# A change to a kernel

A Trainium2 kernel in Tile for eight cores. Each change is traced through the code before it is run; then its result is given, and at the end why.

## The inputs

From the reference program:

~~~python
kernel_name = 'mk_perceiver_d1_seqx_r2_e166c1'
~~~

The reference program's inputs, by name, type and shape, before any split over the cores:

~~~text
x: bfloat16 [4, 128, 512]
ctx_1024: bfloat16 [4, 2048, 512]
L0_xattn_Wq: bfloat16 [512, 512]
L0_xattn_bq: bfloat16 [512]
L0_xattn_Wk: bfloat16 [512, 512]
L0_xattn_bk: bfloat16 [512]
L0_xattn_Wv: bfloat16 [512, 512]
L0_xattn_bv: bfloat16 [512]
L0_xattn_Wo: bfloat16 [512, 512]
L0_xattn_bo: bfloat16 [512]
L0_attn_w_qkv: bfloat16 [1536, 512]
L0_attn_b_qkv: bfloat16 [1536]
L0_ffn_Wr: bfloat16 [512, 8]
L0_ffn_br: bfloat16 [8]
L0_ffn_W1: bfloat16 [8, 512, 1024]
L0_ffn_b1: bfloat16 [8, 1024]
L0_ffn_W2: bfloat16 [8, 1024, 512]
L0_ffn_b2: bfloat16 [8, 512]
~~~

## The kernel

This version passes the check below.

~~~python
import contextlib
import concourse.bass as bass
from concourse import mybir
from concourse.masks import make_identity
from concourse.kernels.custom_comms.operand import get_peer_info
from concourse.libnrt import PhysicalAddress
from concourse.replica_groups import get_hbm_peer, logical_to_physical_core_id
BF = mybir.dt.bfloat16
FH = mybir.dt.float16
F32 = mybir.dt.float32
I32 = mybir.dt.int32
ALU = mybir.AluOpType
ACTF = mybir.ActivationFunctionType
AX = mybir.AxisListType
ET = mybir.EngineType
EPS = 1e-5
ISQ = 1.0 / (32.0 ** 0.5)
ALL8 = ("core_a", "core_b", "hbm")
G8 = [list(range(8))]
ZHI, ZLO = 1e30, 1e-30
def input_shard_spec():
    return {
        "x": (("core_a", "core_b"), None, None),
        "ctx_1024": (("core_a", "core_b"), "hbm", None),
        "L0_ffn_W1": (ALL8, None, None),
        "L0_ffn_W2": (ALL8, None, None),
        "L0_ffn_b1": (ALL8, None),
    }
def kernel(tc, ins, outs):
    nc = tc.nc
    out = outs[0]
    x, ctx = ins["x"], ins["ctx_1024"]
    with contextlib.ExitStack() as es:
        sb = es.enter_context(tc.sbuf_pool(name="sb", bufs=1))
        wk = es.enter_context(tc.sbuf_pool(name="wk", bufs=3))
        ps = es.enter_context(tc.psum_pool(name="ps", bufs=1))
        def T(shape, dt, name):
            return sb.tile(shape, dt, name=name)
        def W(shape, dt):
            return ps.tile(shape, dt, name="w", tag="w", bufs=3)
        def B(tag, shape, dt):
            return ps.tile(shape, dt, name=tag, tag=tag)
        pid_s = nc.sync.partition_id()
        pid_v = nc.vector.partition_id()
        pid_a = nc.scalar.partition_id()
        wz = T([128, 512], BF, "wz")
        nc.vector.memset(wz[:], 0.0)
        onesq = T([128, 128], BF, "onesq")
        nc.vector.memset(onesq[:], 1.0)
        idb = T([128, 128], BF, "idb")
        make_identity(nc, idb[:])
        mhalf = T([128, 1], F32, "mhalf")
        nc.gpsimd.memset(mhalf[:], -0.5)
        iot = T([64, 8], F32, "iot")
        nc.gpsimd.iota(iot[:], pattern=[[1, 8]], base=0, channel_multiplier=0, allow_small_or_imprecise_dtypes=True)
        idh = T([128, 128], FH, "idh")
        nc.gpsimd.tensor_copy(idh[:], idb[:])
        idf = T([128, 128], F32, "idf")
        nc.gpsimd.tensor_copy(idf[:], idb[:])
        brow = T([128, 3, 512], BF, "brow")
        nc.gpsimd.memset(brow[:], 0.0)
        oE = T([128, 3, 512], BF, "oE")
        nc.gpsimd.memset(oE[:], 0.0)
        oL = T([16, 8, 512], BF, "oL")
        pre = T([128, 1], BF, "pre")
        nc.scalar.activation(pre[:], wz[:, 0:1], ACTF.Exp)
        def warm(n, w=512):
            pw = W([128, 512], F32)
            for _ in range(n):
                nc.tensor.matmul(pw[:, 0:w], wz[:, 0:128], wz[:, 0:w], start=True, stop=True)
        x_sb = T([128, 512], BF, "x_sb")
        cx = T([128, 8, 512], BF, "cx")
        wq = T([128, 4, 512], BF, "wq")
        wkk = T([128, 4, 512], BF, "wkk")
        wv = T([128, 4, 512], BF, "wv")
        wo = T([128, 4, 512], BF, "wo")
        wqn = T([128, 12, 512], BF, "wqn")
        xo = T([128, 512], BF, "xo")
        w1 = T([128, 4, 1024], BF, "w1")
        w2 = T([128, 8, 512], BF, "w2")
        wr = T([128, 4, 8], BF, "wr")
        rows = T([1, 3080], BF, "rows")
        bvb = T([128, 512], BF, "bvb")
        b2a = T([128, 512], BF, "b2a")
        nc.gpsimd.memset(b2a[:], 0.0)
        brb = T([64, 8], BF, "brb")
        GT = T([128, 64], BF, "GT")
        nc.gpsimd.memset(GT[:], 0.0)
        def kpn(w):
            return w.rearrange("(k p) n -> p k n", p=128)
        def ctl(eng, a, b):
            eng.dma_start(out=cx[:, a:b, :], in_=ctx[0, 128 * a:128 * b, :].rearrange("(t p) d -> p t d", p=128))
        nrow = {}
        def ldrow(eng, nm, src, o):
            eng.dma_start(out=rows[:, o:o + src.shape[-1]], in_=src)
            nrow[nm] = o
        ctl(nc.sync, 0, 2)
        nc.sync.dma_start(out=x_sb[:], in_=x[0])
        nc.sync.dma_start(out=wkk[:], in_=kpn(ins["L0_xattn_Wk"]))
        ldrow(nc.sync, "bk", ins["L0_xattn_bk"][:].unsqueeze(0), 0)
        nc.sync.dma_start(out=wq[:], in_=kpn(ins["L0_xattn_Wq"]))
        ctl(nc.sync, 2, 4)
        ldrow(nc.sync, "bq", ins["L0_xattn_bq"][:].unsqueeze(0), 512)
        nc.sync.dma_start(out=wv[:], in_=kpn(ins["L0_xattn_Wv"]))
        nc.sync.dma_start(out=bvb[:], in_=ins["L0_xattn_bv"][:].unsqueeze(0).broadcast_to([128, 512]))
        ctl(nc.sync, 4, 6)
        ctl(nc.sync, 6, 8)
        nc.sync.dma_start(out=wqn[:], in_=ins["L0_attn_w_qkv"].rearrange("(o p) d -> p o d", p=128))
        nc.sync.dma_start(out=wo[:], in_=kpn(ins["L0_xattn_Wo"]))
        jj = pid_s % 2
        nc.sync.dma_start(out=xo[0:64, :], in_=x[0, bass.ds(jj * 64, 64), :])
        nc.sync.dma_start(out=xo[64:128, :], in_=x[0].rearrange("(h j q) d -> j q h d", h=16, j=2)[bass.ds(jj, 1)])
        nc.sync.dma_start(out=brow[0:1, 0, :], in_=ins["L0_xattn_bo"][:].unsqueeze(0))
        nc.sync.dma_start(out=brow[0:1, 2, :], in_=ins["L0_xattn_bv"][:].unsqueeze(0))
        nc.sync.dma_start(out=brow[0:1, 1, :], in_=ins["L0_attn_b_qkv"][1024:1536].unsqueeze(0))
        nc.sync.dma_start(out=b2a[0:8, :], in_=ins["L0_ffn_b2"][:, :])
        ldrow(nc.sync, "bqk", ins["L0_attn_b_qkv"][0:1024].unsqueeze(0), 1024)
        ldrow(nc.sync, "b1", ins["L0_ffn_b1"][:], 2048)
        nc.sync.dma_start(out=brb[:], in_=ins["L0_ffn_br"][:].unsqueeze(0).broadcast_to([64, 8]))
        nc.sync.dma_start(out=w1[:], in_=kpn(ins["L0_ffn_W1"][0]))
        nc.sync.dma_start(out=w2[:], in_=kpn(ins["L0_ffn_W2"][0]))
        nc.sync.dma_start(out=wr[:], in_=kpn(ins["L0_ffn_Wr"]))
        def row(nm, a, n):
            o = nrow[nm]
            return rows[:, o + a:o + a + n]
        def cols(nm, n, name):
            t = T([128, n], F32, name)
            pb = W([128, n], F32)
            for c in range(n):
                nc.tensor.matmul(pb[:, c:c + 1], row(nm, 128 * c, 128), onesq[0:1, 0:1], start=True, stop=True)
            nc.scalar.copy(t[:], pb[:])
            return t
        def ln(srcs, n, dst, o=0, mid=None):
            w = 512 // len(srcs)
            st = wk.tile([128, 2, 6], F32, name="st")[o:o + n]
            mv = wk.tile([128, 2], F32, name="mv")[o:o + n]
            rs = wk.tile([128, 1], F32, name="rs")[o:o + n]
            ve = wk.tile([128, 1], F32, name="ve")[o:o + n]
            for i, src in enumerate(srcs):
                nc.vector.bn_stats(st[:, i, :], src)
            nc.vector.bn_aggr(mv, st[:, 0:len(srcs), :])
            nc.vector.tensor_scalar(ve, mv[:, 1:2], EPS, None, op0=ALU.add)
            nc.gpsimd.tensor_tensor(rs, ve, mhalf[o:o + n, :], op=ALU.pow)
            if mid:
                mid()
            if len(srcs) == 2:
                nm = wk.tile([128, 1], F32, name="nm")[o:o + n]
                nc.vector.scalar_tensor_tensor(nm, mv[:, 0:1], -1.0, rs, op0=ALU.mult, op1=ALU.mult)
                nc.scalar.activation(dst[1], srcs[1], ACTF.Identity, scale=rs, bias=nm)
            nc.vector.tensor_scalar(dst[0], srcs[0], mv[:, 0:1], rs, op0=ALU.subtract, op1=ALU.mult)
            return mv[:, 0:1], rs
        xn = T([128, 512], FH, "xn")
        xnT = T([128, 4, 128], FH, "xnT")
        qT = T([128, 4, 128], FH, "qT")
        cT = T([128, 4, 1024], BF, "cT")
        kT = T([128, 4, 1024], BF, "kT")
        Z = T([128, 7, 4, 4], F32, "Z")
        Z7 = T([128, 18], F32, "Z7")
        pv = B("pv", [128, 4, 128], F32)
        wT = T([128, 4, 1536], BF, "wT")
        def trans(i):
            p = W([128, 4, 128], BF)
            for k in range(4):
                nc.tensor.transpose(p[:, k, :], cx[:, i, k * 128:(k + 1) * 128], idb[:])
            (nc.scalar.copy if i == 0 else nc.vector.tensor_copy)(cT[:, :, i * 128:(i + 1) * 128], p[:])
        def wtrans(o, eng=None, tag=None):
            p = B(tag, [128, 4, 128], BF) if tag else W([128, 4, 128], BF)
            for k in range(4):
                nc.tensor.transpose(p[:, k, :], wqn[:, o, k * 128:(k + 1) * 128], idb[:])
            (nc.vector.tensor_copy if eng else nc.scalar.copy)(wT[:, :, o * 128:(o + 1) * 128], p[:])
        def kproj(t0, n, c, dve=False):
            p = W([128, n * 128], F32)
            sl = slice(t0 * 128, (t0 + n) * 128)
            for k in range(4):
                nc.tensor.matmul(p[:], wkk[:, k, c * 128:(c + 1) * 128], cT[:, k, sl], start=(k == 0), stop=(k == 3))
            if dve:
                nc.vector.tensor_scalar(kT[:, c, sl], p[:], bkc[:, c:c + 1], None, op0=ALU.add)
            else:
                nc.scalar.activation(kT[:, c, sl], p[:], ACTF.Identity, bias=bkc[:, c:c + 1])
        def scores(kt, exact=False):
            scs = [B(f"sc{r}", [128, 4, 128], F32) if r > 1 or not exact else W([128, 4, 128], F32) for r in range(4)]
            for c, r in [(c, 2 * h + r) for h in range(2) for c in range(4) for r in range(2)]:
                    nc.tensor.matmul(scs[r][:, c, :], kt[32 * r:32 * r + 32, c, :], qT[32 * r:32 * r + 32, c, :], start=True, stop=True)
            return scs
        def vproj(ct, bias=False):
            p = W([128, 512], F32)
            if bias:
                nc.tensor.matmul(p[:], onesq[:], brow[:, 2, :], start=True, stop=False)
            for k in range(4):
                nc.tensor.matmul(p[:], ct[:, k, :], wv[:, k, :], start=(k == 0 and not bias), stop=(k == 3))
            return p
        def add1(E, t1, a, b):
            nc.vector.tensor_tensor(t1[:, a:b], E[:, a:b, :, 0:64], E[:, a:b, :, 64:128], op=ALU.add)
        def add2(t1, t2, eng=nc.vector):
            eng.tensor_tensor(t2[:], t1[:, :, :, 0:32], t1[:, :, :, 32:64], op=ALU.add)
        def zred(t2, z):
            nc.vector.tensor_reduce(z, t2[:], axis=AX.X, op=ALU.add)
        def vbias(p):
            vb = wk.tile([128, 512], BF, name="vb", bufs=4)
            nc.vector.tensor_tensor(vb[:], p[:], bvb[:], op=ALU.add)
            return vb
        def vscale(vb, z, last=False):
            rz = wk.tile([128, 4, 4], F32, name="rz")
            nc.vector.reciprocal(rz[:], z)
            vs = wk.tile([128, 4, 4, 32], BF, name="vs", bufs=4)
            eng = nc.vector if last else nc.gpsimd
            eng.tensor_tensor(vs[:], vb[:].rearrange("p (c r d) -> p c r d", c=4, r=4), rz[:].rearrange("p r c -> p c r").unsqueeze(3).broadcast_to([128, 4, 4, 32]), op=ALU.mult)
            return vs
        def pvm(E, vs, first, last):
            for c in range(4):
                for r in range(4):
                    nc.tensor.matmul(pv[32 * r:32 * r + 32, c, :], vs[:, c, r, :], E[:, r, c, :], start=(first and c == 0), stop=last, tile_position=(0, 32 * r), skip_group_check=True)
        aS = T([128, 2, 4, 128], BF, "aS")
        aO = T([128, 2, 4, 128], BF, "aO")
        aR = T([128, 2, 4, 128], BF, "aR")
        def evac(dst, ja, jv):
            for z in range(2):
                pvr = pv[:].rearrange("p c (h j q) -> p c h j q", j=2, q=4)
                d1 = dst[:, z, :, 0:64]
                d2 = dst[:, z, :, 64:128].rearrange("p c (q h) -> p c h q", q=4)
                if z == 0:
                    nc.scalar.copy(d1, pv[:, :, bass.ds(ja * 64, 64)])
                    nc.scalar.copy(d2, pvr[:, :, :, bass.ds(ja, 1), :].rearrange("p c h j q -> p c h (j q)"))
                else:
                    nc.vector.tensor_tensor(d1, pv[:, :, bass.ds(jv * 64, 64)], dst[:, 0, :, 0:64], op=ALU.subtract)
                    nc.vector.tensor_tensor(d2, pvr[:, :, :, bass.ds(jv, 1), :].rearrange("p c h j q -> p c h (j q)"), dst[:, 0, :, 64:128].rearrange("p c (q h) -> p c h q", q=4), op=ALU.subtract)
        PEQ = {ET.PE, ET.DVE, ET.Activation}
        with tc.manual_schedule(engines=PEQ):
            warm(9)
            trans(0)
            def mid():
                trans(1)
            bkc = cols("bk", 4, "bkc")
            ln([x_sb[:]], 128, [xn[:]], mid=mid)
            for c in range(4):
                kproj(0, 2, c)
            pt = W([128, 4, 128], FH)
            for k in range(4):
                nc.tensor.transpose(pt[:, k, :], xn[:, k * 128:(k + 1) * 128], idh[:])
            nc.vector.tensor_copy(xnT[:], pt[:])
            trans(2)
            trans(3)
            bqc = cols("bq", 4, "bqc")
            pq = W([128, 4, 128], F32)
            for c in range(4):
                for k in range(4):
                    nc.tensor.matmul(pq[:, c, :], wq[:, k, c * 128:(c + 1) * 128], xnT[:, k, :], start=(k == 0), stop=(k == 3))
            nc.vector.tensor_tensor(qT[:], pq[:], bqc[:].unsqueeze(2).broadcast_to([128, 4, 128]), op=ALU.add)
            kproj(2, 2, 0)
            kproj(2, 2, 1)
            VA = 5
            Es, t2s, ps_, vbs, vss = {}, {}, {}, {}, {}
            def zof(i):
                return Z[:, i] if i < 7 else Z7[:, 1:17].rearrange("p (a b) -> p a b", a=4)
            def sc(i):
                E = Es[i] = wk.tile([128, 4, 4, 128], BF, name="E", bufs=6)
                scs = scores(kT[:, :, i * 128:(i + 1) * 128])
                for r in range(4):
                    nc.scalar.activation(E[:, r], scs[r][:], ACTF.Exp, scale=ISQ)
            def vp(i):
                ps_[i] = vproj(cT[:, :, i * 128:(i + 1) * 128], bias=(i >= VA))
                if i >= VA:
                    vbs[i] = wk.tile([128, 512], BF, name="vb", bufs=4)
                    nc.scalar.copy(vbs[i][:], ps_[i][:])
            def dv(i):
                t1 = wk.tile([128, 4, 4, 64], BF, name="t1")
                t2 = t2s[i] = wk.tile([128, 4, 4, 32], BF, name="t2")
                if i < 7:
                    add1(Es[i], t1, 0, 4)
                else:
                    add1(Es[i], t1, 0, 2)
                if i:
                    zred(t2s[i - 1], zof(i - 1))
                if i == 7:
                    add1(Es[i], t1, 2, 4)
                    nc.vector.tensor_reduce(Z7[:, 0:1], Z[:].rearrange("p a b c -> p (a b c)"), axis=AX.X, op=ALU.min)
                add2(t1, t2, nc.vector if i == 7 else nc.gpsimd)
                if i:
                    vss[i - 1] = vscale(vbs[i - 1], zof(i - 1))
                if i < VA:
                    vbs[i] = vbias(ps_[i])
            def PV(i):
                pvm(Es[i], vss[i], first=(i == 0), last=(i == 7))
            sc(0)
            kproj(2, 2, 2, True)
            kproj(2, 2, 3, True)
            trans(4)
            trans(5)
            sc(1)
            trans(6)
            trans(7)
            vp(0)
            dv(0)
            kproj(4, 4, 0)
            sc(2)
            kproj(4, 4, 1)
            vp(1)
            dv(1)
            sc(3)
            pj = T([64, 3], F32, "pj")
            nc.vector.tensor_copy(pj[:, 0:1], iot[:, bass.ds(pid_v, 1)])
            nc.vector.tensor_copy(pj[:, 1:2], iot[:, bass.ds(pid_v % 2, 1)])
            nc.vector.tensor_copy(pj[:, 2:3], iot[:, bass.ds((pid_v + 1) % 2, 1)])
            kproj(4, 4, 2)
            kproj(4, 4, 3)
            vp(2)
            dv(2)
            sc(4)
            pja = T([64, 2], F32, "pja")
            nc.scalar.copy(pja[:, 0:1], iot[:, bass.ds(pid_a % 2, 1)])
            nc.scalar.copy(pja[:, 1:2], iot[:, bass.ds((pid_a + 1) % 2, 1)])
            PV(0)
            vp(3)
            dv(3)
            sc(5)
            PV(1)
            vp(4)
            dv(4)
            sc(6)
            PV(2)
            vp(5)
            dv(5)
            sc(7)
            PV(3)
            vp(6)
            dv(6)
            PV(4)
            vp(7)
            dv(7)
            PV(5)
            for o, tag in ((0, "sc2"), (1, "sc3"), (2, None)):
                wtrans(o, 0, tag)
            nc.vector.tensor_reduce(Z7[:, 17:18], Z[:].rearrange("p a b c -> p (a b c)"), axis=AX.X, op=ALU.max)
            zred(t2s[7], zof(7))
            PV(6)
            wtrans(3)
            vss[7] = vscale(vbs[7], zof(7), last=True)
            zz = T([128, 2], F32, "zz")
            nc.vector.tensor_reduce(zz[:, 0:1], Z7[:, 1:18], axis=AX.X, op=ALU.max)
            nc.vector.tensor_reduce(zz[:, 1:2], Z7[:, 0:17], axis=AX.X, op=ALU.min)
            zb = T([128, 1], F32, "zb")
            nc.vector.tensor_scalar(zb[:], zz[:, 0:1], ZHI, None, op0=ALU.is_gt)
            bad = T([128, 1], BF, "bad")
            nc.vector.scalar_tensor_tensor(bad[:], zz[:, 1:2], ZLO, zb[:], op0=ALU.is_lt, op1=ALU.add)
            PV(7)
            pf = W([1, 1], F32)
            nc.tensor.matmul(pf[:], bad[:], onesq[:, 0:1], start=True, stop=True)
            fl = T([1, 1], I32, "fl")
            nc.vector.tensor_scalar(fl[:], pf[:], 0.5, None, op0=ALU.is_gt)
            evac(aS, (pid_a + 1) % 2, (pid_v + 1) % 2)
            X1a = B("sc0", [128, 256], F32)
            X1b = B("sc1", [128, 256], F32)
            for X, n0 in ((X1a, 0), (X1b, 256)):
                nc.tensor.matmul(X[:], idb[:], xo[:, n0:n0 + 256], start=True, stop=False, skip_group_check=True)
                nc.tensor.matmul(X[:], onesq[:], brow[:, 0, n0:n0 + 256], start=False, stop=False, skip_group_check=True)
            warm(3)
        wrf = T([128, 4, 8], F32, "wrf")
        nc.gpsimd.tensor_copy(wrf[:], wr[:])
        sel = T([128, 4, 4, 16], BF, "sel")
        nc.gpsimd.memset(sel[:], 0.0)
        flv = nc.values_load(fl[0:1, 0:1], engines=(ET.PE, ET.DVE, ET.Activation, ET.Pool, ET.SP), min_val=0, max_val=1)
        with tc.If(flv != 0):
            nc.tensor.matmul(pv[:].rearrange("p a b -> p (a b)"), wz[:, 0:128], wz[:], start=True, stop=False, skip_group_check=True)
            with tc.For_i(0, 8) as i:
                kS = wk.tile([128, 4, 128], BF, name="kS", bufs=1)
                cS = wk.tile([128, 4, 128], BF, name="cS", bufs=1)
                nc.vector.tensor_copy(kS[:], kT[:, :, bass.ds(i * 128, 128)])
                nc.vector.tensor_copy(cS[:], cT[:, :, bass.ds(i * 128, 128)])
                scs = scores(kS, exact=True)
                E = wk.tile([128, 4, 4, 128], BF, name="E", bufs=6)
                for r in range(4):
                    m = wk.tile([128, 4], F32, name="smax")
                    d = wk.tile([128, 4, 128], F32, name="sdif", bufs=1)
                    nc.vector.tensor_reduce(m[:], scs[r][:], axis=AX.X, op=ALU.max)
                    nc.vector.tensor_tensor(d[:], scs[r][:], m[:].unsqueeze(2).broadcast_to([128, 4, 128]), op=ALU.subtract)
                    nc.scalar.activation(E[:, r], d[:], ACTF.Exp, scale=ISQ)
                p = vproj(cS)
                zx = wk.tile([128, 4, 4], F32, name="zx")
                t1 = wk.tile([128, 4, 4, 64], BF, name="t1")
                t2 = wk.tile([128, 4, 4, 32], BF, name="t2")
                add1(E, t1, 0, 4)
                add2(t1, t2)
                zred(t2, zx[:])
                pvm(E, vscale(vbias(p), zx[:]), False, False)
            evac(aS, (pid_a + 1) % 2, (pid_v + 1) % 2)
            evac(aO, pid_a % 2, pid_v % 2)
        with tc.collective(replica_groups=G8, shared_outs=[aR[:]], sems=1, alternate_barrier_sems=True) as cc:
            (sem,) = cc.sems
            for arm in tc.SwitchCoreId([ET.Pool], n=128):
                peer = get_hbm_peer(arm.pa)
                cc.remote_dma(aR[:], aS[:], remote_sem=sem, pid=peer.peer_pid, routing_id=peer.peer_routing_id, dma_engine_mask=peer.peer_dma_mask)
            cc.wait_inc(sem, 16, acquire=[aR[:]])
        with tc.manual_schedule(engines={ET.PE, ET.DVE, ET.Activation}):
            evac(aO, pid_a % 2, pid_v % 2)
            bqkc = cols("bqk", 8, "bqkc")
            wtrans(4, 1, "sc2")
            wtrans(5, 1, "sc3")
            for src, z, X, n0 in [(aO, 0, X1a, 0), (aO, 0, X1b, 256), (aO, 1, X1a, 0), (aO, 1, X1b, 256), (aR, 0, X1a, 0), (aR, 1, X1a, 0), (aR, 0, X1b, 256), (aR, 1, X1b, 256)]:
                        for c in range(4):
                            nc.tensor.matmul(X[:], src[:, z, c, :], wo[:, c, n0:n0 + 256], start=False, stop=(src is aR and z == 1 and c == 3), skip_group_check=True)
            def mid():
                for o, eng, tag in ((6, 0, "sc2"), (9, 1, "sc3"), (7, 0, None), (10, 1, None), (8, 0, "pv")):
                    wtrans(o, eng, tag)
            h1a = T([64, 256], BF, "h1a")
            h1b = T([64, 256], BF, "h1b")
            ln([X1a[0:64, :], X1b[0:64, :]], 64, [h1a[:], h1b[:]], mid=mid)
            warm(2)
            hT = T([128, 4, 64], BF, "hT")
            p = W([128, 4, 64], BF)
            for k in range(4):
                nc.tensor.transpose(p[:, k, :], (h1a, h1b)[k // 2][:, (k % 2) * 128:(k % 2) * 128 + 128], idb[0:64, 0:64])
            nc.vector.tensor_copy(hT[:], p[:])
            warm(2)
            qk2 = [T([128, 2, 2, 64], BF, f"qk2{hf}") for hf in range(2)]
            for hf in range(2):
                p = W([128, 2, 2, 64], F32)
                for qk in range(2):
                    for c2 in range(2):
                        o = 4 * qk + 2 * hf + c2
                        for k in range(4):
                            nc.tensor.matmul(p[:, qk, c2, :], wT[:, k, o * 128:(o + 1) * 128], hT[:, k, :], start=(k == 0), stop=(k == 3))
                nc.vector.tensor_tensor(qk2[hf][:], p[:], bqkc[:].rearrange("p (q f c) -> p f q c", q=2, f=2)[:, hf].unsqueeze(3).broadcast_to([128, 2, 2, 64]), op=ALU.add)
            wtrans(11, 0, "sc2")
            warm(1)
            Ps = []
            for r in range(4):
                sc = W([128, 2, 64], F32) if r == 1 else B(("pv", "", "sc2", "sc3")[r], [128, 2, 64], F32)
                for c in range(4):
                    half = c % 2
                    nc.tensor.matmul(sc[64 * half:64 * half + 64, c // 2, :], qk2[c // 2][32 * r:32 * r + 32, 0, c % 2, :], qk2[c // 2][32 * r:32 * r + 32, 1, c % 2, :], start=True, stop=True, tile_position=(32 * r, 64 * half), skip_group_check=True)
                m2 = wk.tile([128, 2], F32, name="m2", bufs=4)
                P = wk.tile([128, 2, 64], BF, name="P", bufs=4)
                nc.vector.tensor_reduce(m2[:], sc[:], axis=AX.X, op=ALU.max)
                nm2 = wk.tile([128, 2], F32, name="nm2", bufs=4)
                nc.vector.tensor_scalar(nm2[:], m2[:], -ISQ, None, op0=ALU.mult)
                rs2 = wk.tile([128, 2], F32, name="rs2", bufs=4)
                for c2 in range(2):
                    nc.scalar.activation(P[:, c2, :], sc[:, c2, :], ACTF.Exp, scale=ISQ, bias=nm2[:, c2:c2 + 1], accum_out=rs2[:, c2:c2 + 1])
                Ps.append((P, rs2))
            du = T([64, 16], F32, "du")
            dt4 = T([64, 4], F32, "dt4")
            m16 = T([128, 16], F32, "m16")
            nc.vector.tensor_reduce(du[:], idf[0:64, 0:64].rearrange("p (t u) -> p u t", u=16), axis=AX.X, op=ALU.add)
            nc.vector.tensor_reduce(dt4[:], idf[0:64, 0:64].rearrange("p (t u) -> p t u", u=16), axis=AX.X, op=ALU.add)
            nc.vector.tensor_reduce(m16[:], idf[:].rearrange("p (r u) -> p u r", u=16), axis=AX.X, op=ALU.add)
            b1f = cols("b1", 8, "b1f")
            va = T([64, 512], BF, "va")
            pw = W([64, 512], F32)
            for k in range(4):
                nc.tensor.matmul(pw[:], hT[:, k, :], wT[:, k, 1024:1536], start=(k == 0), stop=False)
            nc.tensor.matmul(pw[:], onesq[:, 0:64], brow[:, 1, :], start=False, stop=True)
            warm(2)
            PTs = []
            for hf in range(2):
                pp = W([64, 4, 128], BF)
                for r2 in range(2):
                    P, rs2 = Ps[2 * hf + r2]
                    rr2 = wk.tile([128, 2], F32, name="rr2", bufs=4)
                    nc.vector.reciprocal(rr2[:], rs2[:])
                    Pn = wk.tile([128, 2, 64], BF, name="Pn", bufs=4)
                    nc.vector.tensor_tensor(Pn[:], P[:], rr2[:].unsqueeze(2).broadcast_to([128, 2, 64]), op=ALU.mult)
                    for c2 in range(2):
                        nc.tensor.transpose(pp[:, r2 * 2 + c2, :], Pn[:, c2, :], idb[:])
                    if hf == 0 and r2 == 0:
                        warm(1)
                PT = T([64, 4, 128], BF, f"PT{hf}")
                if hf == 0:
                    nc.scalar.copy(va[:], pw[:])
                    nc.scalar.copy(PT[:], pp[:])
                else:
                    nc.vector.tensor_copy(PT[:], pp[:])
                PTs.append(PT)
            warm(1)
            oC = T([32, 16, 4, 4, 4], BF, "oC")
            for hf in range(2):
                p = W([32, 16, 4, 4, 2], F32)
                for r2 in range(2):
                    for c in range(4):
                        r = 2 * hf + r2
                        h = 4 * c + r
                        nc.tensor.matmul(p[:, :, :, c, r2].rearrange("d u q -> d q u"), va[:, 32 * h:32 * h + 32], PTs[hf][:, r2 * 2 + c // 2, 64 * (c % 2):64 * (c % 2) + 64], start=True, stop=True, skip_group_check=True)
                (nc.scalar.copy if hf == 0 else nc.vector.tensor_copy)(oC[:, :, :, :, 2 * hf:2 * hf + 2].rearrange("d u q c r -> d (u q c) r"), p[:].rearrange("d u q c r -> d (u q c) r"))
            warm(2)
            for u in range(16):
                nc.tensor.matmul((X1a, X1b)[u // 8][64:128, 32 * (u % 8):32 * (u % 8) + 32], oC[:, u].rearrange("d q c r -> d (q c r)"), idb[0:32, 0:32], start=False, stop=True, tile_position=(0, 64), skip_group_check=True)
            warm(8)
            t16 = [T([128, 256], BF, f"t16{i}") for i in range(2)]
            mu2, rs_2 = ln([X1a[64:128, :], X1b[64:128, :]], 64, [t16[0][64:128, :], t16[1][64:128, :]], 64)
            p = W([128, 4, 64], BF)
            for k in range(4):
                nc.tensor.transpose(p[:, k, :], t16[k // 2][64:128, (k % 2) * 128:(k % 2) * 128 + 128], idb[64:128, 64:128])
            tT = [T([128, 4, 32], BF, f"tT{h}") for h in range(2)]
            for h in range(2):
                nc.vector.tensor_copy(tT[h][:], p[:, :, 32 * h:32 * h + 32])
            t32 = T([128, 512], F32, "t32")
            for X, n0 in ((X1a, 0), (X1b, 256)):
                nc.vector.tensor_scalar(t32[64:128, n0:n0 + 256], X[64:128, :], mu2, rs_2, op0=ALU.subtract, op1=ALU.mult)
            warm(4)
            p = W([128, 4, 64], F32)
            for k in range(4):
                nc.tensor.transpose(p[:, k, :], t32[64:128, k * 128:(k + 1) * 128], idf[64:128, 64:128])
            tTf = T([128, 4, 64], F32, "tTf")
            nc.vector.tensor_copy(tTf[:], p[:])
        tA = [T([128, 8, 128], BF, f"tA{h}") for h in range(2)]
        lg = T([64, 8], F32, "lg")
        mx = T([64, 8], F32, "mx")
        ix = T([64, 8], mybir.dt.uint32, "ix")
        ixf = T([64, 1], F32, "ixf")
        ex = T([64, 8], F32, "ex")
        se = T([64, 1], F32, "se")
        Gt = T([64, 8], F32, "Gt")
        GA = T([64, 8, 8], F32, "GA")
        hm = T([128, 8, 512], BF, "hm")
        ftags = ["pv", "sc2", "sc3"]
        def hpart(n):
            h, m = divmod(n, 8)
            p = B(ftags[n % 3], [128, 256], F32)
            for k in range(4):
                rhs = tA[h][:].rearrange("p R (k t u) -> p k t R u", k=4, t=2)[:, k]
                nc.tensor.matmul(p[:], w1[:, k, m * 128:(m + 1) * 128], rhs, start=(k == 0), stop=(k == 3))
            dst = hm[:, m, 256 * h:256 * h + 256]
            if n % 2 == 0:
                nc.scalar.activation(dst, p[:], ACTF.Relu, bias=b1f[:, m:m + 1])
            else:
                nc.vector.tensor_scalar(dst, p[:], b1f[:, m:m + 1], 0.0, op0=ALU.add, op1=ALU.max)
        mq = tc.manual_schedule(engines={ET.PE})
        mq.__enter__()
        with tc.collective(replica_groups=G8, shared_outs=[tA[0][:], tA[1][:], GA[:]], sems=3) as cc:
            incs = [cc.remote_dma_broadcast_einops(tA[h][:], tT[h][:].rearrange("p k t -> p (k t)"), remote_sem=cc.sems[h], repeat="R p f -> S p R f") for h in range(2)]
            cc.wait_inc(cc.sems[0], incs[0], acquire=[tA[0][:]])
            hpart(0)
            p = W([64, 8], F32)
            for k in range(4):
                nc.tensor.matmul(p[:], tTf[:, k, :], wrf[:, k, :], start=(k == 0), stop=(k == 3))
            nc.vector.tensor_tensor(lg[:], p[:], brb[:], op=ALU.add)
            nc.vector.max(mx[:], lg[:])
            nc.vector.max_index(ix[:], mx[:], lg[:])
            nc.vector.tensor_copy(ixf[:], ix[:, 0:1])
            nc.vector.tensor_scalar(ex[:], lg[:], mx[:, 0:1], None, op0=ALU.subtract)
            nc.scalar.activation(ex[:], ex[:], ACTF.Exp)
            nc.vector.tensor_reduce(se[:], ex[:], axis=AX.X, op=ALU.add)
            nc.vector.reciprocal(se[:], se[:])
            nc.vector.tensor_scalar(Gt[:], iot[:], ixf[:], se[:], op0=ALU.is_equal, op1=ALU.mult)
            for n in range(1, 8):
                hpart(n)
            incs.append(cc.remote_dma_broadcast_einops(GA[:], Gt[:], remote_sem=cc.sems[2], repeat="R p f -> S p R f"))
            cc.wait_inc(cc.sems[1], incs[1], acquire=[tA[1][:]])
            cc.wait_inc(cc.sems[2], incs[2], acquire=[GA[:]])
            for n in range(8, 16):
                if n == 12:
                    pg = W([8, 64], F32)
                    nc.tensor.transpose(pg[:], Gt[:], idf[0:64, 0:64])
                    nc.vector.tensor_copy(GT[0:8, :], pg[:])
                hpart(n)
        for t in range(4):
            nc.gpsimd.tensor_copy(sel[:, t, t, :], m16[:])
        L = T([64, 8, 16], F32, "L")
        nc.vector.tensor_tensor(L[:], GA[:, :, bass.ds(pid_v, 1)].broadcast_to([64, 8, 16]), du[:].unsqueeze(1).broadcast_to([64, 8, 16]), op=ALU.mult)
        g = T([128, 4], F32, "g")
        rb = T([128, 4, 512], BF, "rb")
        of = [T([128, 512], BF, f"of{i}") for i in range(2)]
        pieces = [(0, 0, 512), (1, 0, 512), (2, 0, 512), (3, 0, 384), (3, 384, 512)]
        tags = ["sc2", "sc3", "pv", "sc2", "sc3"]
        def collect(cc, rows, src, dst, sem):
            for arm in tc.SwitchCoreId([ET.Pool], n=256):
                def pa(r):
                    k = arm.logical - arm.logical % 8 + r
                    return PhysicalAddress.from_phys(logical_to_physical_core_id(k, arm.node_id_4), node_id=arm.node_id_4)
                r = arm.logical % 8
                peer = get_peer_info(arm.pa, pa(0))
                slot = 4 * (r % 2) + r // 2
                for i, q in enumerate(rows):
                    d = dst[16 * slot:16 * slot + 16, i, :] if len(rows) > 1 else dst[16 * slot:16 * slot + 16, :]
                    cc.remote_dma(d, src[64 + 16 * q:80 + 16 * q, :], remote_sem=sem, pid=peer.peer_pid, routing_id=peer.peer_routing_id, dma_engine_mask=peer.peer_dma_mask)
                if r == 0:
                    inc = sum(len(rows) * bin(get_peer_info(pa(i), pa(0)).peer_dma_mask).count("1") for i in range(8))
                    cc.wait_inc(sem, inc, acquire=[dst[:]])
        with tc.collective(replica_groups=G8, shared_outs=[rb[:], oE[:], oL[:]], sems=7, alternate_barrier_sems=True) as cc:
            incs = []
            def add(n):
                tt, a, b = pieces[n]
                cc.wait_inc(cc.sems[n], incs[n], acquire=[rb[:, tt:tt + 1, a:b]])
                for X, n0 in ((X1a, 0), (X1b, 256)):
                    lo, hi = max(a, n0), min(b, n0 + 256)
                    if lo < hi:
                        nc.tensor.matmul(X[64:128, lo - n0:hi - n0], sel[:, tt].rearrange("p a b -> p (a b)"), rb[:, tt, lo:hi], start=False, stop=True, tile_position=(0, 64), skip_group_check=True)
            def out_rows(o):
                nc.scalar.copy(o[64:128, 0:256], X1a[64:128, :])
                nc.vector.tensor_copy(o[64:128, 256:512], X1b[64:128, :])
            for n, (tt, a, b) in enumerate(pieces):
                ys = T([128, 1, b - a], BF, f"ys{n}")
                p = B(tags[n], [128, b - a], F32)
                for m in range(8):
                    nc.tensor.matmul(p[:], hm[:, m, tt * 128:(tt + 1) * 128], w2[:, m, a:b], start=(m == 0), stop=(m == 7))
                if n == 0:
                    pg = W([128, 4], F32)
                    nc.tensor.matmul(pg[:], L[:].rearrange("p a b -> p (a b)"), dt4[:], start=True, stop=True)
                    nc.vector.tensor_copy(g[:], pg[:])
                    for X, n0 in ((X1a, 0), (X1b, 256)):
                        nc.tensor.matmul(X[64:128, :], GT[:], b2a[:, n0:n0 + 256], start=False, stop=True, tile_position=(0, 64), skip_group_check=True)
                if n % 2:
                    nc.scalar.activation(ys[:, 0, :], p[:], ACTF.Copy, scale=g[:, tt:tt + 1])
                else:
                    nc.vector.tensor_scalar(ys[:, 0, :], p[:], g[:, tt:tt + 1], None, op0=ALU.mult)
                incs.append(cc.remote_dma_broadcast_einops(rb[:, tt:tt + 1, a:b], ys[:], remote_sem=cc.sems[n], rearrange="R (S u) t n -> S (R u) t n", sizes={"u": 16}))
            for n in range(3):
                add(n)
            out_rows(of[0])
            collect(cc, (0, 1, 2), of[0], oE, cc.sems[5])
            add(3)
            add(4)
            out_rows(of[1])
            inc = cc.remote_dma_broadcast_einops(oL[:], of[1][112:128, :], remote_sem=cc.sems[6], repeat="R p f -> S p R f")
            cc.wait_inc(cc.sems[6], inc, acquire=[oL[:]])
        mq.__exit__(None, None, None)
        ov = out[:, :, :].rearrange("b (h j q) d -> j (b h) (q d)", j=2, q=4)
        nc.sync.dma_start(out=ov[:, :, 0:1536], in_=oE[:].rearrange("p q f -> p (q f)"))
        ol = out[:, :, :].rearrange("b (h j q) d -> q j h b d", j=2, q=4)[3]
        for j, eng in ((0, nc.scalar), (1, nc.sync)):
            eng.dma_start(out=ol[j], in_=oL[:].rearrange("p (b j) f -> j p b f", j=2)[j])
~~~

## The check

Each version is built for the chip and then run in the instruction-level simulator with its race detector on. The run must end, and the outputs must be finite and agree with the reference within bounds. A version can fail by a data race, a semaphore race, a deadlock, NaN or inf, wrong values, a read of memory that it has not written, or a refusal by the build. The simulator fills memory that was never written with NaN and refuses most reads of bytes that still belong to an earlier tile. Tile gives a tile its slot at its first write; tiles of one tag take their slots in the order in which the code first writes them, while other ready work may be reordered; a deadlock over slots is found when the kernel is built.

## Change 1, to the kernel above

~~~diff
--- before.py
+++ after.py
@@ -210,20 +210,13 @@
             for c in range(4):
                 for r in range(4):
                     nc.tensor.matmul(pv[32 * r:32 * r + 32, c, :], vs[:, c, r, :], E[:, r, c, :], start=(first and c == 0), stop=last, tile_position=(0, 32 * r), skip_group_check=True)
-        aS = T([128, 2, 4, 128], BF, "aS")
-        aO = T([128, 2, 4, 128], BF, "aO")
-        aR = T([128, 2, 4, 128], BF, "aR")
+        aS = T([128, 4, 128], FH, "aS")
+        aO = T([128, 4, 128], FH, "aO")
+        aR = T([128, 4, 128], FH, "aR")
         def evac(dst, ja, jv):
-            for z in range(2):
-                pvr = pv[:].rearrange("p c (h j q) -> p c h j q", j=2, q=4)
-                d1 = dst[:, z, :, 0:64]
-                d2 = dst[:, z, :, 64:128].rearrange("p c (q h) -> p c h q", q=4)
-                if z == 0:
-                    nc.scalar.copy(d1, pv[:, :, bass.ds(ja * 64, 64)])
-                    nc.scalar.copy(d2, pvr[:, :, :, bass.ds(ja, 1), :].rearrange("p c h j q -> p c h (j q)"))
-                else:
-                    nc.vector.tensor_tensor(d1, pv[:, :, bass.ds(jv * 64, 64)], dst[:, 0, :, 0:64], op=ALU.subtract)
-                    nc.vector.tensor_tensor(d2, pvr[:, :, :, bass.ds(jv, 1), :].rearrange("p c h j q -> p c h (j q)"), dst[:, 0, :, 64:128].rearrange("p c (q h) -> p c h q", q=4), op=ALU.subtract)
+            pvr = pv[:].rearrange("p c (h j q) -> p c h j q", j=2, q=4)
+            nc.scalar.copy(dst[:, :, 0:64], pv[:, :, bass.ds(ja * 64, 64)])
+            nc.vector.tensor_copy(dst[:, :, 64:128].rearrange("p c (q h) -> p c h q", q=4), pvr[:, :, :, bass.ds(jv, 1), :].rearrange("p c h j q -> p c h (j q)"))
         PEQ = {ET.PE, ET.DVE, ET.Activation}
         with tc.manual_schedule(engines=PEQ):
             warm(9)
@@ -395,12 +388,9 @@
             bqkc = cols("bqk", 8, "bqkc")
             wtrans(4, 1, "sc2")
             wtrans(5, 1, "sc3")
-            for src, z, X, n0 in [(aO, 0, X1a, 0), (aO, 0, X1b, 256), (aO, 1, X1a, 0), (aO, 1, X1b, 256), (aR, 0, X1a, 0), (aR, 1, X1a, 0), (aR, 0, X1b, 256), (aR, 1, X1b, 256)]:
-                        for c in range(4):
-                            nc.tensor.matmul(X[:], src[:, z, c, :], wo[:, c, n0:n0 + 256], start=False, stop=(src is aR and z == 1 and c == 3), skip_group_check=True)
-            def mid():
-                for o, eng, tag in ((6, 0, "sc2"), (9, 1, "sc3"), (7, 0, None), (10, 1, None), (8, 0, "pv")):
-                    wtrans(o, eng, tag)
+            for src, X, n0 in [(aO, X1a, 0), (aO, X1b, 256), (aR, X1a, 0), (aR, X1b, 256)]:
+                for c in range(4):
+                    nc.tensor.matmul(X[:], src[:, c, :], wo[:, c, n0:n0 + 256], start=False, stop=(src is aR and c == 3), skip_group_check=True)
             h1a = T([64, 256], BF, "h1a")
             h1b = T([64, 256], BF, "h1b")
             ln([X1a[0:64, :], X1b[0:64, :]], 64, [h1a[:], h1b[:]], mid=mid)
~~~

### Trace

1. The hunks, in the diff's order.
 - Hunk 1a: `aS`, `aO`, `aR` change from `[128, 2, 4, 128]` BF to `[128, 4, 128]` FH, which is 2048 to 1024 bytes per partition each.
 - Hunk 1b: `evac` loses the z loop. ScalarE copies `dst[:, :, 0:64]` and VectorE copies `dst[:, :, 64:128]`, both from `pv`.
 - Hunk 2a: the output projection goes from eight (src, z, X) passes to four, accumulating into `X1a` and `X1b` (tags sc0, sc1).
 - Hunk 2b: the second `def mid()` and its five `wtrans` calls are deleted. Those calls used tags sc2, sc3, w and pv and wrote `wT` blocks 6, 9, 7, 10, 8. The `ln(..., mid=mid)` line after them remains.

2. Hunk 1a, the exchange. `cc.remote_dma(aR[:], aS[:], remote_sem=sem, ...)` now moves 128 partitions of 1024 bytes, and source and destination agree in shape and dtype. The wait is `cc.wait_inc(sem, 16, acquire=[aR[:]])`. Does 16 depend on the size? The Trainium skill's DMA page ties the full count to the engines that take part, and the diff leaves the `dma_engine_mask` argument as it was. The count stands.

3. Hunk 1b, shapes. `pvr` is `[128, 4, 16, 2, 4]` as p c h j q. Selecting one j and folding gives `[128, 4, 16, 4]`. The destination `dst[:, :, 64:128].rearrange("p c (q h) -> p c h q", q=4)` is `[128, 4, 16, 4]` too. The first copy is `[128, 4, 64]` on both sides. Columns 0:64 and 64:128 together fill each tile, so neither the DMA nor the matmul meets an unwritten column in `aS` or `aO`.

4. Hunk 1b, engines and offsets. `ja` is used by `nc.scalar` and comes from `pid_a`; `jv` is used by `nc.vector` and comes from `pid_v`, so each dynamic offset sits on its own engine. Each instruction reads one PSUM tensor and writes fp16 to SBUF, which both engines may do; the narrow-write rule concerns PSUM destinations only. Earlier, the z=1 subtraction read what the z=0 copy wrote, which ordered the two engines. Can ScalarE and VectorE now read the `pv` bank at once? `pv` is 4*128*4 = 2048 bytes, one whole bank, and read against read does collide in hardware. Tile, however, serializes any pair of accesses from two engines to one bank within a tensor, and both accesses are on the same tile `pv`. No collision follows.

5. Hunk 2a, operands. `src[:, c, :]` is FH `[128, 128]` stationary and `wo[:, c, n0:n0 + 256]` is BF `[128, 256]` moving. Is an fp16 operand against a bf16 one accepted? The printed kernel pairs `wq` (BF) with `xnT` (FH) in `pq`, and `kT` (BF) with `qT` (FH) in `scores`; both are 2-byte types and fp32 output goes to PSUM. The Trainium skill does not say more about the mix, but that pairing is built already with the roles swapped. fp16 keeps about 11 significant bits of a softmax-weighted value, so dropping the residual plane costs little.

6. Hunk 2a, accumulation. `X1a` is opened with `start=True` by the `idb` matmul on `xo`, then takes `brow`, then four matmuls from `aO` and four from `aR`, all with `start=False`. The stop flag falls on `src is aR and c == 3`, once for each of X1a and X1b. The order X1a, X1b, X1a, X1b is harmless because they are two tiles, hence two banks. The `wo` sum over c = 0..3 is complete for each source. Closed.

7. Hunk 2b, the name. `ln([X1a[0:64, :], X1b[0:64, :]], 64, [h1a[:], h1b[:]], mid=mid)` still needs a `mid`. Is it undefined? A `with` block opens no scope, and `def mid(): trans(1)` in the first manual schedule bound `mid` in `kernel`. The name therefore resolves to that earlier function, and there is no NameError. When `ln` reaches `if mid: mid()`, it runs `trans(1)`: four transposes of `cx[:, 1, ...]` into a W tile, then a VectorE copy into `cT[:, :, 128:256]`. This rewrites the same values, and no later printed line reads `cT`. Harmless in itself.

8. Hunk 2b, the lost writes. `wT` is `[128, 4, 1536]` in the bufs=1 pool, with twelve blocks of 128 columns written only by `wtrans`. The remaining calls are:
 - `for o, tag in ((0, "sc2"), (1, "sc3"), (2, None)): wtrans(o, 0, tag)` writes blocks 0, 1, 2.
 - `wtrans(3)` writes block 3.
 - `wtrans(4, 1, "sc2")` and `wtrans(5, 1, "sc3")` write blocks 4 and 5.
 - `wtrans(11, 0, "sc2")` writes block 11.
 Blocks 6, 7, 8, 9, 10, columns 768 to 1407, have no writer left under any name. `wT` is its own tile, and no memset covers it.

9. Who reads them? The q/k loop uses `o = 4 * qk + 2 * hf + c2`.
 - hf=0: qk=0 gives o = 0, 1 and qk=1 gives o = 4, 5. All are written.
 - hf=1, qk=0: o = 2, 3. Written.
 - hf=1, qk=1: c2=0 gives o = 6, so `wT[:, k, o * 128:(o + 1) * 128]` with k=0 is columns 768:896. These bytes were never written. c2=1 gives o = 7, the same.
 This is the stationary operand of an ordinary matmul in straight-line code, so every core reaches it on every schedule.

10. The second reader is `nc.tensor.matmul(pw[:], hT[:, k, :], wT[:, k, 1024:1536], start=(k == 0), stop=False)`, which covers blocks 8 to 11, of which only 11 is filled. It comes after the o = 6 matmul on the same engine. If the first read were let through, the NaN fill would pass through `qk2[1]` into the heads whose c is 2 or 3, and this read would spoil almost every column of `va`. It would surface as NaN afterwards.

11. Does the removal also break slots? The tags sc2, sc3 and pv lose one user each and w trades two for one. The next `B("pv", ...)` in the score loop waits on the release of the original `pv`, whose last readers are the `evac(aO, ...)` copies that stand earlier in the same manual schedule. Tags sc2 and sc3 run in written order. No cycle appears, and the space used in SBUF falls.

12. Weighing. The fp16 rewrite of the exchange holds together: shapes, counts, bank order and accumulation flags all close. The deletion of the second `mid` lets the stale name bind to `trans(1)`, so the build should go through while five blocks of `wT` stay unfilled. The certain and earliest fault is the PE read of `wT` columns 768:896 at hf=1, qk=1, c2=0. The forecast is failure by a read of memory that was never written, with NaN as its visible consequence and the nearest alternative label.

Verdict before the run: it reads memory that it has not written, or goes out of bounds (chance of passing: 2 in 100).

### Result

The version read memory that it had not written, or went out of bounds.

~~~text
concourse.bass_interp.WorkerFailure: Worker process crashed during simulation: 3 (exit code 1), 4 (exit code 1)
Worker 3 raised RuntimeError: Attempt to read data for sbuf tensor wT_184 (id: 40) accessed memory that's uninitialized
(The other workers' errors are in this exception's `raised`, and on stderr.)
~~~

## Trying a fix

Steps 8 and 9 found this fault: the message's uninitialized sbuf tensor `wT_184` is `wT`, read while blocks 6 to 10 have no writer. Workers 3 and 4 are the worker processes that the message lists as crashed. The deleted `def mid()` held the five `wtrans` calls; it has to return before `ln` uses the name.

~~~diff
--- before.py
+++ after.py
@@ -392,4 +392,7 @@
                 for c in range(4):
                     nc.tensor.matmul(X[:], src[:, c, :], wo[:, c, n0:n0 + 256], start=False, stop=(src is aR and c == 3), skip_group_check=True)
+            def mid():
+                for o, eng, tag in ((6, 0, "sc2"), (9, 1, "sc3"), (7, 0, None), (10, 1, None), (8, 0, "pv")):
+                    wtrans(o, eng, tag)
             h1a = T([64, 256], BF, "h1a")
             h1b = T([64, 256], BF, "h1b")
~~~

Blocks 6 to 10 are written again before the q/k and `va` matmuls, so all twelve blocks of `wT` are filled, with the tags and order of the passing version. What remains is the fp16 exchange: one plane instead of two, fp16 against bf16 in the `wo` matmuls, and rounding near 11 bits that could shift an expert choice. The mix already occurs in `scores`, so the risk looks small. Chance of passing: 88 in 100.

The patched version passed the check.

The run confirms that the restored lines cure the fault: blocks 6 to 10 of `wT` are written before both readers. The patched version was not run on a chip. The patch adds no order beyond that of the first kernel and keeps the fp16 exchange, giving up only the deletion of `mid`. The pass covers the hunks together on the check's inputs. It does not show whether the `flv != 0` branch was entered.

## Why change 1 failed

The rule that decides the case comes from the check: a read by an ordinary matmul of memory that was never written is refused. Before the change, the second `mid`, called inside `ln`, rebound the name and filled the five blocks ahead of both readers. The first message gives no instruction; o = 6 is the likely one, being first in written order on PE. A chip would be harmed too: by the code, those K columns and V columns would be projected through whatever SBUF held (not run).

The trace in hindsight. Steps 7 to 9 decided it and hold: the stale `mid`, the five blocks without a writer, and o = 6 as first reader. Step 10 is false in "almost every column of `va`": blocks 8, 9 and 10 spoil 384 of the 512 columns, and block 11 is sound. The patched version keeps the fp16 exchange, the count of 16, the mixed fp16 and bf16 operands and the four-pass accumulation of steps 2 to 6, and together they satisfy the check. The run named no second fault.

To carry over. When a diff deletes a local function whose name is still passed on, find the earlier binding of that name, then list each block the deleted body wrote and look for its remaining writers and readers.
